# A change to a kernel

A Trainium2 kernel in Tile for eight cores. Each change is traced through the code before it is run; then its result is given, and at the end why.

## The inputs

From the reference program:

~~~python
kernel_name = 'mk_conv_seq_d2_conv_nchw128_4f1c5e'
~~~

The reference program's inputs, by name, type and shape, before any split over the cores:

~~~text
x: bfloat16 [4, 128, 64, 64]
L0_conv_norm_w: bfloat16 [128]
L0_conv_norm_b: bfloat16 [128]
L0_conv_qkv_w: bfloat16 [384, 128]
L0_conv_qkv_b: bfloat16 [384]
L0_conv_proj_w: bfloat16 [128, 128]
L0_conv_proj_b: bfloat16 [128]
L1_conv_w1: bfloat16 [128, 128, 3, 3]
L1_conv_g1: bfloat16 [128]
L1_conv_b1: bfloat16 [128]
L1_conv_w_off: bfloat16 [18, 128, 3, 3]
L1_conv_b_off: bfloat16 [18]
L1_conv_w2: bfloat16 [128, 128, 3, 3]
L1_conv_g2: bfloat16 [128]
L1_conv_b2: bfloat16 [128]
~~~

## The kernel

This version passes the check below.

~~~python
import numpy as np
import ml_dtypes
import concourse.bass as bass
import concourse.tile as tile
from concourse import mybir
from concourse.libnrt import get_dma_mask_from_physical
from concourse.replica_groups import CoreAddress, logical_to_physical_core_id
BF = mybir.dt.bfloat16
F32 = mybir.dt.float32
ACT = mybir.ActivationFunctionType
ALU = mybir.AluOpType
AX = mybir.AxisListType
ET = mybir.EngineType
GROUPS = [list(range(8))]
NARMS = 512
SCHEDULE = """
PT9:V hy00 hx00 PT3:V PT4:V hx01 hy01 hy11 hp00 PT12:V PT2:V hp01 G0e:SS PT11:V G0b:SVSS PT7:V PT5:S PT13:V
G0d:SVSS PT6:V PT0:V G0c:VSSS PT1:V PT14:V G0a:SSVV hx11 PT15:V PT10:V s3_2:S s7_2:S s1_1:V s0_1:S s3_0:V
s3_1:S s2_0:S s2_1:V s0_2:S s2_2:S s0_0:V s7_1:S s1_2:V s1_0:S s6_1:V s4_0:S hy10 hp11 hx10 c0_0 s5_0:V s5_2:S
s4_1:V s6_0:S s6_2:S c0_1 hp10 s4_2:S G1c:SVSV s7_0:S s5_1:S c0_2 G1b:SVSV G1e:SV PT8:V G1d:SVSS c1_0 G1a:SVVS
c1_1 c1_2 s10_1:S s13_2:V s14_2:S s8_0:V s11_2:S s9_1:S s8_1:V s9_2:S s10_2:S s11_1:V s9_0:S s15_1:V s10_0:S
s11_0:V s8_2:S s15_0:S s15_2:S s14_1:V s13_1:S s13_0:V s14_0:V fa s12_0:S s12_1:V c2_0 c2_1 s12_2:S c2_2 c3_4
c3_3
"""
def input_shard_spec():
    return {"x": (("core_a", "core_b"), None, None, None)}
def _consts():
    ident = np.eye(128, dtype=np.float32)
    E = np.zeros((128, 176), np.float32)
    E8 = np.zeros((128, 176), np.float32)
    sel = np.zeros((128, 4, 128), np.float32)
    for t in range(4):
        for m in range(32):
            if m < 25:
                E[32 * t + m, 60 + (m // 5) * 14 + m % 5] = 1.0
            k = 7 * t + m - 25
            if m >= 25 and k < 25:
                E8[32 * t + m, 60 + (k // 5) * 14 + k % 5] = 1.0
            for j in range(2):
                for ax in range(2):
                    if m < 25:
                        tap, shift = 4 * j + t, m
                    elif j == 0 and k < 25:
                        tap, shift = 8, k
                    else:
                        tap, shift = None, None
                    for ch in range(4):
                        if tap is None:
                            sel[32 * ch + 18, 2 * j + ax, 32 * t + m] = 5.0
                        else:
                            sel[32 * ch + 9 * ax + tap, 2 * j + ax, 32 * t + m] = 1.0
                            sel[32 * ch + 18, 2 * j + ax, 32 * t + m] = -((shift // 5 if ax == 0 else shift % 5) - 2)
    cb = np.concatenate([ident, E, E8, sel.reshape(128, 512)], axis=1).astype(ml_dtypes.bfloat16)
    grp = np.zeros((128, 128), np.float32)
    for g in range(32):
        grp[4 * g:4 * g + 4, 4 * g:4 * g + 4] = 0.25
    one18 = np.zeros((128, 2), np.float32)
    one18[18::32, 0] = 1.0
    pick = np.zeros((128, 3), np.float32)
    pick[0:16:2, 0] = -0.125
    pick[1:16:2, 1] = 0.125
    pick[0:16:2, 2] = 0.125
    cf = np.concatenate([grp * 0.75, one18, ident, pick], axis=1).astype(np.float32)
    pos = np.zeros((2, 32, 2048), np.float32)
    n = np.arange(2048)
    for hh in range(2):
        pos[hh, 18] = 1.0
        pos[hh, 19] = 32 * hh + n // 64
        pos[hh, 20] = n % 64
    seld = np.zeros((32, 18, 128), np.float32)
    p = np.arange(128)
    for t in range(9):
        for ax in range(2):
            seld[9 * ax + t, 2 * t + ax] = 1.0
            seld[19 + ax, 2 * t + ax] = 1.0
            seld[18, 2 * t + ax] = (t % 3 - 1 - p % 64) if ax else (t // 3 - 1 - p // 64)
    mask = np.zeros((2, 128, 2), np.float32)
    mask[1, :, 0] = 1.0
    mask[0, :, 1] = 1.0
    return cb, cf, mask, pos, seld
def kernel(tc, ins, outs):
    nc = tc.nc
    out = outs[0]
    x = ins["x"]
    V, S, T, G = nc.vector, nc.scalar, nc.tensor, nc.gpsimd
    cb_np, cf_np, mask_np, pos_np, seld_np = _consts()
    cb_d = nc.inline_tensor(cb_np, name="constb")
    cf_d = nc.inline_tensor(cf_np, name="constf")
    mk_d = nc.inline_tensor(mask_np, name="constm")
    pos_d = nc.inline_tensor(pos_np, name="constp")
    seld_d = nc.inline_tensor(seld_np, name="consts")
    from contextlib import ExitStack
    es = ExitStack()
    with es:
        P1 = es.enter_context(tc.sbuf_pool(name="persist", bufs=1))
        st_pool = es.enter_context(tc.sbuf_pool(name="small", bufs=1))
        ats = ExitStack()
        AT = ats.enter_context(tc.sbuf_pool(name="attn", bufs=1))
        x2 = x.rearrange("b c h w -> (b c) (h w)")
        mh = P1.tile([128, 1], F32, name="mh")
        V.memset(mh[:], -0.5)
        warm = P1.tile([128, 1], F32, name="warm")
        S.activation(warm[:], mh[:], ACT.Exp)
        xs = AT.tile([128, 4096], BF, name="xs")
        for i in range(4):
            nc.sync.dma_start(out=xs[:, i * 1024:(i + 1) * 1024], in_=x2[:, i * 1024:(i + 1) * 1024])
        cb = P1.tile([128, 992], BF, name="cb")
        nc.scalar.dma_start(out=cb[:, 0:128], in_=cb_d[:, 0:128])
        wqkv = P1.tile([128, 3, 128], BF, name="wqkv")
        nc.scalar.dma_start(out=wqkv[:], in_=ins["L0_conv_qkv_w"].rearrange("(t d) c -> d t c", t=3))
        cf = P1.tile([128, 261], F32, name="cf")
        nc.scalar.dma_start(out=cf[:], in_=cf_d[:, :])
        wp = P1.tile([128, 128], BF, name="wp")
        nc.scalar.dma_start(out=wp[:], in_=ins["L0_conv_proj_w"][:, :])
        vec = P1.tile([128, 10], BF, name="vec")
        vnames = ["L0_conv_norm_w", "L0_conv_norm_b", None, None, None, "L0_conv_proj_b",
                  "L1_conv_g1", "L1_conv_b1", "L1_conv_g2", "L1_conv_b2"]
        nc.gpsimd.dma_start(out=vec[:, 0:1], in_=ins["L0_conv_norm_w"].rearrange("(c o) -> c o", o=1))
        nc.gpsimd.dma_start(out=vec[:, 1:2], in_=ins["L0_conv_norm_b"].rearrange("(c o) -> c o", o=1))
        nc.gpsimd.dma_start(out=vec[:, 2:5], in_=ins["L0_conv_qkv_b"].rearrange("(t d) -> d t", t=3))
        pid = nc.partition_id()
        h = pid % 2
        partner = nc.s_assert_within(pid + 1 - 2 * h, 0, 7)
        xq = AT.tile([128, 2048], BF, name="xq")
        nc.sync.dma_start(out=xq[:], in_=x2[:, bass.ds(h * 2048, 2048)])
        w1n = AT.tile([128, 128, 9], BF, name="w1n")
        nc.sync.dma_start(out=w1n[:], in_=ins["L1_conv_w1"].rearrange("o c a b -> o c (a b)"))
        w2n = AT.tile([128, 128, 9], BF, name="w2n")
        nc.sync.dma_start(out=w2n[:], in_=ins["L1_conv_w2"].rearrange("o c a b -> o c (a b)"))
        won = AT.tile([18, 128, 9], BF, name="won")
        nc.sync.dma_start(out=won[:], in_=ins["L1_conv_w_off"].rearrange("o c a b -> o c (a b)"))
        nc.sync.dma_start(out=cb[:, 128:992], in_=cb_d[:, 128:992])
        for i, n in enumerate(vnames):
            if n and i >= 5:
                nc.sync.dma_start(out=vec[:, i:i + 1], in_=ins[n].rearrange("(c o) -> c o", o=1))
        mk = P1.tile([128, 2], F32, name="mk")
        nc.sync.dma_start(out=mk[:], in_=mk_d[bass.ds(h, 1), :, :].rearrange("o p f -> (o p) f"))
        boff = P1.tile([128, 1], BF, name="boff")
        G.memset(boff[:], 0.0)
        for i in range(4):
            nc.sync.dma_start(out=boff[32 * i:32 * i + 18, :], in_=ins["L1_conv_b_off"].rearrange("(c o) -> c o", o=1))
        ident = cb[:, 0:128]
        Em = cb[:, 128:304]
        Em8 = cb[:, 304:480]
        sel = cb[:, 480:992].rearrange("p (j m) -> p j m", j=4)
        grp = cf[:, 0:128]
        idf = cf[:, 130:258]
        pick = cf[0:16, 258:261]
        def smalls(n, f=1, dt=F32, p=128):
            return st_pool.tile([p, f], dt, name=n)
        xT = AT.tile([128, 32, 130], BF, name="xT")
        G.memset(xT[:, :, 128:130], 1.0)
        one = P1.tile([128, 1], F32, name="one")
        G.memset(one[:], 1.0)
        yp = P1.tile([128, 34, 66], BF, name="yp")
        G.memset(yp[:], 0.0)
        o1 = P1.tile([128, 38, 70], BF, name="o1")
        G.memset(o1[:], 0.0)
        w1T = P1.tile([128, 9, 128], BF, name="w1T")
        w2T = P1.tile([128, 9, 128], BF, name="w2T")
        woT = P1.tile([128, 9, 32], BF, name="woT")
        G.memset(woT[:], 0.0)
        qq = AT.tile([128, 2048], BF, name="qq")
        Wf = P1.tile([128, 128], BF, name="Wf")
        fb = P1.tile([128, 1], F32, name="fb")
        EPS = 1e-5
        ybnd = P1.tile([128, 2, 64], BF, name="ybnd")
        yrcv = P1.tile([128, 8, 2, 64], BF, name="yrcv")
        z1 = AT.tile([128, 32, 64], BF, name="z1")
        pay = AT.tile([128, 384], BF, name="pay")
        rcv = AT.tile([128, 8, 384], BF, name="rcv")
        hal = AT.tile([128, 2, 192], BF, name="hal")
        bn1 = smalls("bn1", 30)
        def dummies(n, pool, name):
            pd = pool.tile([128, 512], F32, name=name)
            for _ in range(n):
                T.matmul(pd[:], ident, xs[:, 0:512], start=True, stop=True)
        def bn_moments(tag, bns, st=None):
            mv = smalls(tag + "mv", 2)
            if st is None:
                st = smalls(tag + "st", 3)
            V.bn_aggr(mv[:], bns[:])
            V.tensor_scalar(mv[:, 1:2], mv[:, 1:2], EPS, None, ALU.add)
            V.tensor_copy(st[:, 0:1], mv[:, 0:1])
            V.tensor_scalar(st[:, 2:3], mv[:, 0:1], -0.125, None, ALU.mult)
            V.scalar_tensor_tensor(st[:, 1:2], mv[:, 0:1], mv[:, 0:1], mv[:, 1:2], ALU.mult, ALU.add)
            alls = st_pool.tile([128, 8, st.shape[1]], F32, name=tag + "all")
            return st, alls
        def bn_affine(tag, alls, gcol, bcol):
            sm = smalls(tag + "sm", alls.shape[2])
            V.tensor_reduce(sm[:], alls[:].rearrange("p r f -> p f r"), axis=AX.X, op=ALU.add)
            nm = sm[:, 2:3]
            nv = smalls(tag + "nv")
            V.scalar_tensor_tensor(nv[:], sm[:, 0:1], nm, sm[:, 1:2], ALU.mult, ALU.add)
            rr = smalls(tag + "rr")
            G.tensor_tensor(rr[:], nv[:], mh[:], ALU.pow)
            aa = smalls(tag + "aa")
            V.tensor_tensor(aa[:], rr[:], vecf[:, gcol:gcol + 1], ALU.mult)
            bb = smalls(tag + "bb")
            V.scalar_tensor_tensor(bb[:], nm, aa[:], vecf[:, bcol:bcol + 1], ALU.mult, ALU.add)
            return aa, bb, sm
        with tc.psum_pool(name="ps", bufs=4) as psS, tc.psum_pool(name="pacc", bufs=2) as psA, \
                tc.sbuf_pool(name="pT", bufs=4) as pTp, tc.sbuf_pool(name="ox", bufs=2) as oxp, \
                tc.manual_schedule(engines={ET.PE, ET.Activation, ET.DVE}):
            vecf = P1.tile([128, 10], F32, name="vecf")
            def tokens(g):
                pt = psS.tile([128, 8, 128], BF, name="ps")
                for i in range(8):
                    kt = g * 8 + i
                    T.transpose(pt[:, i, :], xs[:, kt * 128:(kt + 1) * 128], ident)
                return lambda eng: eng(xT[:, g * 8:(g + 1) * 8, 0:128], pt[:])
            def conv_weights(k):
                wn, wT, m = ((w1n, w1T, 128), (w2n, w2T, 128), (won, woT, 18))[k // 3]
                t0 = 3 * (k % 3)
                pt = psS.tile([128, 3, 128], BF, name="ps")
                for t in range(3):
                    T.transpose(pt[:, t, 0:m], wn[:, :, t0 + t], ident[0:m, 0:m])
                return lambda eng: eng(wT[:, t0:t0 + 3, 0:m], pt[:, :, 0:m])
            bn = smalls("bn", 36)
            sums = smalls("sums", 4)
            junk = AT.tile([128, 512], BF, name="junk")
            dv, av = 0, 0
            for i in range(8):
                sl = xs[:, i * 512:(i + 1) * 512]
                if i in (1, 3):
                    S.activation(junk[:], sl, ACT.Copy, accum_out=sums[:, av:av + 1])
                    S.activation(junk[:], sl, ACT.Square, accum_out=sums[:, 2 + av:3 + av])
                    av += 1
                else:
                    V.bn_stats(bn[:, dv * 6:(dv + 1) * 6], sl)
                    dv += 1
            ev = tokens(0)
            setup = psA.tile([128, 2, 512], F32, name="acc")
            pA = setup[:, 0, :].rearrange("p (a b) -> p a b", a=4)
            gp = setup[:, 1, :]
            T.matmul(pA[:, 0, :], wqkv[:, 0, :], wqkv[:, 1, :], start=True, stop=True)
            pw = psS.tile([128, 128], BF, name="ps")
            T.transpose(pw[:], wp[:], ident)
            ev1 = tokens(1)
            ev(S.copy)
            At = smalls("At", 128, BF)
            S.mul(At[:], pA[:, 0, :], -1.0)
            wpT = smalls("wpT", 128, BF)
            S.copy(wpT[:], pw[:])
            T.matmul(pA[:, 1, :], wqkv[:, 2, :], wpT[:], start=True, stop=True)
            Wpv = smalls("Wpv", 128, BF)
            S.mul(Wpv[:], pA[:, 1, :], -1.0)
            ev1(S.copy)
            ev2 = tokens(2)
            dummies(2, psS, "ps")
            mv = smalls("mv", 2)
            s3 = smalls("s3", 2)
            V.tensor_reduce(s3[:], sums[:].rearrange("p (a b) -> p a b", a=2), axis=AX.X, op=ALU.add)
            V.bn_aggr(mv[:], bn[:])
            ms = smalls("ms", 3)
            V.tensor_scalar(s3[:], s3[:], 1.0 / 3072.0, None, ALU.mult)
            V.tensor_scalar(s3[:, 1:2], s3[:, 1:2], EPS / 0.75, None, ALU.add)
            V.tensor_tensor(ms[:, 0:1], mv[:, 0:1], s3[:, 0:1], ALU.add)
            V.tensor_tensor(s3[:, 1:2], mv[:, 1:2], s3[:, 1:2], ALU.add)
            V.scalar_tensor_tensor(ms[:, 1:2], mv[:, 0:1], mv[:, 0:1], s3[:, 1:2], ALU.mult, ALU.add)
            V.tensor_scalar(ms[:, 2:3], ms[:, 0:1], -1.0, None, ALU.mult)
            T.matmul(gp[:, 0:3], grp, ms[:], start=True, stop=True)
            gs = smalls("gs", 3)
            V.tensor_copy(gs[:], gp[:, 0:3])
            nv = smalls("nv")
            V.scalar_tensor_tensor(nv[:], gs[:, 0:1], gs[:, 2:3], gs[:, 1:2], ALU.mult, ALU.add)
            rs = smalls("rs")
            G.tensor_tensor(rs[:], nv[:], mh[:], ALU.pow)
            V.tensor_copy(vecf[:, 0:5], vec[:, 0:5])
            a0 = smalls("a0")
            V.tensor_tensor(a0[:], rs[:], vecf[:, 0:1], ALU.mult)
            Ata = smalls("Ata", 128, BF)
            V.tensor_scalar(Ata[:], pA[:, 0, :], a0[:], None, ALU.mult)
            nb0 = smalls("nb0", 1, BF)
            V.scalar_tensor_tensor(nb0[:], gs[:, 0:1], a0[:], vecf[:, 1:2], ALU.mult, ALU.subtract)
            a0s = smalls("a0s")
            V.tensor_scalar(a0s[:], a0[:], 128.0 ** -0.5, None, ALU.mult)
            for k in range(5):
                conv_weights(k)(S.copy)
            def queries(i):
                pQ = psS.tile([128, 512], F32, name="ps")
                T.matmul(pQ[:], Ata[:], xq[:, i * 512:(i + 1) * 512], start=True, stop=True)
                return lambda: V.tensor_scalar(qq[:, i * 512:(i + 1) * 512], pQ[:], a0s[:], qb[:], ALU.mult, ALU.add)
            q0 = queries(0)
            T.matmul(gp[:, 3:4], At[:], nb0[:], start=True, stop=False)
            T.matmul(gp[:, 3:4], wqkv[:, 1, :], vec[:, 2:3], start=False, stop=True)
            dummies(5, psS, "ps")
            qb = smalls("qb")
            V.tensor_scalar(qb[:], gp[:, 3:4], a0s[:], None, ALU.mult)
            q0()
            ev2(V.tensor_copy)
            ORDER = (0, 3, 2, 1)
            pTs, accs, post = {}, {}, {}
            def s_step(i):
                kt, q0 = i % 32, ORDER[i // 32] * 512
                ps = psS.tile([128, 512], F32, name="ps")
                T.matmul(ps[:], xs[:, kt * 128:(kt + 1) * 128], qq[:, q0:q0 + 512], start=True, stop=True)
                pT = pTp.tile([128, 512], BF, name="pT")
                S.activation(pT[:], ps[:], ACT.Exp)
                pTs[i] = pT
            def av_step(i):
                kt, n = i % 32, i // 32
                if kt == 0:
                    accs[n] = psA.tile([128, 2, 512], F32, name="acc")
                for qt in range(4):
                    T.matmul(accs[n][:, qt // 2, (qt % 2) * 129:(qt % 2) * 129 + 129],
                             pTs[i][:, qt * 128:(qt + 1) * 128], xT[:, kt, 0:129],
                             start=(kt == 0 and qt % 2 == 0), stop=(kt == 31), skip_group_check=True)
            rcs = smalls("rcs", 16)
            def normalise(n):
                acc = accs[n]
                rc = rcs[:, 4 * n:4 * n + 4]
                ox = oxp.tile([128, 4, 128], BF, name="ox")
                for qt in range(4):
                    c0 = (qt % 2) * 129
                    V.reciprocal(rc[:, qt:qt + 1], acc[:, qt // 2, c0 + 128:c0 + 129])
                for qt in range(4):
                    c0 = (qt % 2) * 129
                    if n == 3 and qt % 2:
                        S.activation(ox[:, qt, :], acc[:, qt // 2, c0:c0 + 128], ACT.Copy, scale=rc[:, qt:qt + 1])
                    else:
                        V.tensor_scalar(ox[:, qt, :], acc[:, qt // 2, c0:c0 + 128], rc[:, qt:qt + 1], None, ALU.mult)
                post[n] = ox
            def untoken(n):
                po = psS.tile([128, 512], BF, name="ps")
                for qt in range(4):
                    T.transpose(po[:, qt * 128:(qt + 1) * 128], post[n][:, qt, :], ident)
                oxT = oxp.tile([128, 512], BF, name="oxT")
                V.tensor_copy(oxT[:], po[:])
                post[n] = oxT
            def project(n):
                qi = ORDER[n]
                pj = psS.tile([128, 512], F32, name="ps")
                T.matmul(pj[:], Wf[:], post[n][:], start=True, stop=True)
                yv = yp[:, 1 + 8 * qi:9 + 8 * qi, 1:65]
                V.scalar_tensor_tensor(yv, pj[:].rearrange("p (r c) -> p r c", c=64), fb[:],
                                       xq[:, qi * 512:(qi + 1) * 512].rearrange("p (r c) -> p r c", c=64), ALU.add, ALU.add)
            def weights_f():
                V.tensor_scalar(Wf[:], pA[:, 1, :], a0[:], None, ALU.mult)
                V.tensor_copy(vecf[:, 5:10], vec[:, 5:10])
                for g in (6, 8):
                    V.tensor_scalar(vecf[:, g:g + 1], vecf[:, g:g + 1], 8.0 ** 0.5, None, ALU.mult)
                T.matmul(gp[:, 4:5], Wpv[:], nb0[:], start=True, stop=False)
                T.matmul(gp[:, 4:5], wpT[:], vec[:, 4:5], start=False, stop=True)
                V.tensor_tensor(fb[:], gp[:, 4:5], vecf[:, 5:6], ALU.add)
            s_step(0)
            s_step(1)
            weights_f()
            for i in range(2, 130):
                if i < 128:
                    s_step(i)
                av_step(i - 2)
                if i == 8:
                    tokens(3)(V.tensor_copy)
                if i in (12, 15, 18):
                    queries({12: 3, 15: 2, 18: 1}[i])()
                if i in (45, 48, 51, 54):
                    conv_weights((i - 45) // 3 + 5)(V.tensor_copy)
                n = (i - 33) // 32
                if n >= 0 and n < 4:
                    k = (i - 33) % 32
                    if k == 0:
                        normalise(n)
                    if n < 3 and k == 5:
                        untoken(n)
                    if n < 3 and k == 8:
                        project(n)
                    if n == 1 and k == 9:
                        V.tensor_copy(ybnd[:, 0, :], yp[:, 1, 1:65])
                        V.tensor_copy(ybnd[:, 1, :], yp[:, 32, 1:65])
                        with tc.collective(replica_groups=GROUPS, shared_outs=[yrcv[:]], sems=1) as cc:
                            inc = cc.remote_dma_broadcast_einops(
                                yrcv[:].rearrange("p r a b -> p r (a b)"), ybnd[:].rearrange("p a b -> p (a b)"),
                                remote_sem=cc.sems[0], repeat="R p f -> S p R f")
                            cc.wait_inc(cc.sems[0], inc, acquire=[yrcv[:]])
                    if n == 2 and k == 20:
                        for (r, e, m) in ((0, 1, 0), (33, 0, 1)):
                            V.tensor_scalar(yp[:, r, 1:65], yrcv[:, bass.ds(partner, 1), e, :].rearrange("p o f -> p (o f)"),
                                            mk[:, m:m + 1], None, ALU.mult)
                        bofff = P1.tile([128, 1], F32, name="bofff")
                        V.tensor_tensor(bofff[:], boff[:], cf[:, 128:129], ALU.add)
            pzs = {(3, None): psA.tile([128, 2, 512], F32, name="acc")}
            def conv1_taps(ch, dxs, first, last, half=None):
                key = (ch, half)
                if first and ch != 3:
                    pzs[key] = psA.tile([128, 2, 512], F32, name="acc") if ch == 0 else psS.tile([128, 512], F32, name="ps")
                nr = 8 if half is None else 4
                row = 8 * ch + (4 if half else 0)
                pz = pzs[key][:, 0, :] if ch in (0, 3) else pzs[key][:, 0:64 * nr]
                for dx in dxs:
                    for dy in range(3):
                        T.matmul(pz, w1T[:, 3 * dx + dy, :], yp[:, row + dx:row + dx + nr, dy:dy + 64],
                                 start=(first and dx == dxs[0] and dy == 0), stop=(last and dx == dxs[-1] and dy == 2))
                if last:
                    n = {3: 0, 0: 1, 2: 2, 1: 3}[ch] + (1 if half else 0)
                    V.bn_stats(bn1[:, n * 6:(n + 1) * 6], pz)
                    S.copy(z1[:, row:row + nr, :], pz.rearrange("p (r c) -> p r c", c=64))
            conv1_taps(3, (0, 1, 2), True, True)
            untoken(3)
            conv1_taps(0, (0, 1), True, False)
            project(3)
            conv1_taps(2, (1, 2), True, False)
            conv1_taps(0, (2,), False, True)
            V.tensor_copy(pay[:, 0:192], z1[:, 0:3, :].rearrange("p a b -> p (a b)"))
            V.tensor_copy(pay[:, 192:384], z1[:, 29:32, :].rearrange("p a b -> p (a b)"))
            conv1_taps(2, (0,), False, True)
            conv1_taps(1, (0, 1, 2), True, True, 0)
            conv1_taps(1, (0, 1, 2), True, True, 1)
            row1, all1 = bn_moments("n1", bn1)
            with tc.collective(replica_groups=GROUPS, shared_outs=[rcv[:], all1[:]], sems=2) as cc:
                inc2 = cc.remote_dma_broadcast_einops(rcv[:], pay[:], remote_sem=cc.sems[1], repeat="R p f -> S p R f")
                inc = cc.remote_dma_broadcast_einops(all1[:], row1[:], remote_sem=cc.sems[0], repeat="R p f -> S p R f")
                cc.wait_inc(cc.sems[0], inc, acquire=[all1[:]])
                cc.wait_inc(cc.sems[1], inc2, acquire=[rcv[:]])
            dummies(6, psS, "ps")
            a1, b1, _ = bn_affine("n1", all1, 6, 7)
            dummies(10, psS, "ps")
            G.tensor_copy(hal[:, 0], rcv[:, bass.ds(partner, 1), 192:384].rearrange("p o f -> p (o f)"))
            G.tensor_copy(hal[:, 1], rcv[:, bass.ds(partner, 1), 0:192].rearrange("p o f -> p (o f)"))
            o1p = P1.tile([128, 8, 38, 14], BF, name="o1p")
            def panels(r0, r1):
                w = o1[:, r0:r1, 0:14]
                src = bass.AP(w.tensor, w.offset, [w.ap[0], [8, 8], [70, r1 - r0], [1, 14]])
                V.tensor_copy(o1p[:, :, r0:r1, :], src)
            NA = 12
            S.activation(o1[:, 3:3 + NA, 3:67], z1[:, 0:NA, :], ACT.Relu, bias=b1[:], scale=a1[:])
            ht = AT.tile([128, 2, 192], BF, name="ht")
            zt = AT.tile([128, 32 - NA, 64], BF, name="zt")
            V.tensor_scalar(zt[:], z1[:, NA:32, :], a1[:], b1[:], ALU.mult, ALU.add)
            V.tensor_scalar(o1[:, 3 + NA:35, 3:67], zt[:], 0.0, None, ALU.max)
            V.tensor_scalar(ht[:], hal[:], a1[:], b1[:], ALU.mult, ALU.add)
            for (r, e) in ((0, 0), (35, 1)):
                V.tensor_scalar(o1[:, r:r + 3, 3:67], ht[:, e, :].rearrange("p (a b) -> p a b", b=64),
                                0.0, mk[:, e:e + 1], ALU.max, ALU.mult)
            panels(0, 14)
            panels(14, 38)
        ats.close()
        AG = es.enter_context(tc.sbuf_pool(name="agp", bufs=1))
        ag = AG.tile([128, 8, 2, 1024], BF, name="ag")
        cvs = ExitStack()
        CV = cvs.enter_context(tc.sbuf_pool(name="cv", bufs=1))
        off = P1.tile([128, 512], BF, name="off")
        PT = CV.tile([112, 128, 128], BF, name="PT")
        wgt = CV.tile([128, 2, 2048], BF, name="wgt")
        Gs = CV.tile([112, 2, 9, 2, 8, 64], BF, name="Gs")
        smp = CV.tile([128, 16, 9, 2, 64], BF, name="smp")
        z2s = CV.tile([128, 2048], F32, name="z2s")
        bn2 = smalls("bn2", 30)
        fin = P1.tile([128, 2, 1024], BF, name="fin")
        engines = []
        def evac(dst, src):
            (V.tensor_copy if engines.pop(0) == "V" else S.copy)(dst, src)
        with tc.psum_pool(name="bk", bufs=7) as bk, tc.psum_pool(name="bk2", bufs=1) as bk2, tc.sbuf_pool(name="hat", bufs=2) as hp, \
                tc.manual_schedule(engines={ET.PE, ET.Activation, ET.DVE}):
            for k in range(2):
                pz = bk.tile([128, 512], F32, name="bk")
                for i in range(9):
                    for ch in range(4):
                        dx, dy = ((1, 2, 0) if ch == 0 else (1, 0, 2))[i // 3], i % 3
                        r0 = 2 + 8 * ch + 4 * k + dx
                        T.matmul(pz[32 * ch:32 * ch + 32, 0:256], woT[:, 3 * dx + dy, :], o1[:, r0:r0 + 4, 2 + dy:66 + dy],
                                 start=(i == 0), stop=(i == 8))
                if k:
                    V.tensor_scalar(off[:, 256:512], pz[:, 0:256], bofff[:], None, ALU.add)
                else:
                    S.activation(off[:, 0:256], pz[:, 0:256], ACT.Identity, bias=bofff[:])
            lim = CV.tile([128, 2, 512], BF, name="lim")
            G.tensor_scalar(lim[:, 0], off[:], 2.0, None, ALU.is_le)
            G.tensor_scalar(lim[:, 1], off[:], -2.0, None, ALU.is_ge)
            G.tensor_tensor(lim[:, 0], lim[:, 0], lim[:, 1], ALU.mult)
            den = smalls("den", 32)
            G.tensor_scalar(den[:, 0:16], rcs[:], 1e25, None, ALU.is_le)
            G.tensor_scalar(den[:, 16:32], rcs[:], 1e-30, None, ALU.is_ge)
            okc = smalls("okc", 2)
            okf = smalls("okf", 1)
            def flags():
                V.tensor_reduce(okc[:, 0:1], lim[:, 0], axis=AX.X, op=ALU.min)
                V.tensor_reduce(okc[:, 1:2], den[:], axis=AX.X, op=ALU.min)
                V.tensor_tensor(okf[:], okc[:, 0:1], okc[:, 1:2], ALU.mult)
                V.tensor_scalar(row2[:, 3:4], okf[:], -1.0, 1.0, ALU.mult, ALU.add)
            row2 = smalls("row2", 4)
            def patches(R):
                pt = bk.tile([112, 8, 128], BF, name="bk")
                for i in range(8):
                    T.transpose(pt[:, i, :], o1p[:, i, 2 * R:2 * R + 8, :].rearrange("p r c -> p (r c)"), ident)
                evac(PT[:, 8 * R:8 * R + 8, :], pt[:])
            hb = {}
            def hat_abs(H, j, ax):
                hb[H, j, ax] = hp.tile([128, 1024], BF, name="hb%d" % ax)
                phs = []
                for ch in (2 * H, 2 * H + 1):
                    ph = bk.tile([128, 512], F32, name="bk")
                    T.matmul(ph[:], sel[32 * ch:32 * ch + 32, 2 * j + ax, :],
                             off[32 * ch:32 * ch + 32, :], start=True, stop=True)
                    phs.append(ph)
                for i in range(2):
                    S.activation(hb[H, j, ax][:, i * 512:(i + 1) * 512], phs[i][:], ACT.Abs)
            def hat_prod(H, j):
                for ax in range(2):
                    V.tensor_scalar(hb[H, j, ax][:], hb[H, j, ax][:], 1.0, -1.0, ALU.min, ALU.add)
                V.tensor_tensor(wgt[:, j, 1024 * H:1024 * H + 1024], hb[H, j, 0][:], hb[H, j, 1][:], ALU.mult)
            def weights(H, taps, avals):
                pgs = {(t, a): bk.tile([112, 8, 64], F32, name="bk") for a in avals for t in taps}
                for b in range(8):
                    for (t, a), pg in pgs.items():
                        tl = t % 4
                        sh = (a + t // 3) * 14 + b + t % 3
                        rows = slice(0, 128) if t == 8 else slice(32 * tl, 32 * tl + 32)
                        em = Em8 if t == 8 else Em
                        wv = wgt[rows, 0 if t == 8 else t // 4, :].rearrange("p (R a C b) -> p a b R C", a=2, b=8, C=8)
                        T.matmul(pg[:, b, :], em[rows, 60 - sh:60 - sh + 112], wv[:, a, b, 8 * H:8 * H + 8],
                                 start=True, stop=True)
                for (t, a), pg in pgs.items():
                    evac(Gs[:, H, t, a], pg[:])
            def sample(R, c0, nb):
                H = R // 8
                pb = bk.tile([128, 512], F32, name="bk")
                for i in range(nb):
                    blk = R * 8 + c0 + i
                    T.matmul(pb[:, i * 144:(i + 1) * 144], PT[:, blk, :], Gs[:, H, :, :, :, blk - 64 * H],
                             start=True, stop=True)
                evac(smp[:, R, :, :, 8 * c0:8 * (c0 + nb)].rearrange("p t a (i b) -> p (t a) i b", b=8),
                     pb[:, 0:nb * 144].rearrange("p (i ta b) -> p ta i b", i=nb, b=8))
            pzs = {}
            def conv2(ch, t0, t1, half=None):
                key = (ch, half)
                if t0 == 0:
                    pzs[key] = bk.tile([128, 512], F32, name="bk") if ch == 3 else bk2.tile([128, 512], F32, name="bk2")
                nr = 4 if half is None else 2
                r0 = 4 * ch + (2 if half else 0)
                pz = pzs[key][:, 0:128 * nr]
                for t in range(t0, t1):
                    T.matmul(pz.rearrange("p (R f) -> p R f", R=nr), w2T[:, t, :],
                             smp[:, r0:r0 + nr, t].rearrange("p R a c -> p R (a c)"), start=(t == 0), stop=(t == 8))
                if t1 == 9:
                    n = ch + (1 if half else 0)
                    V.bn_stats(bn2[:, n * 6:(n + 1) * 6], pz)
                    S.copy(z2s[:, r0 * 128:(r0 + nr) * 128], pz)
            T4, T8 = (0, 1, 2, 3), (4, 5, 6, 7)
            def step(u):
                u, engs = (u + ":").split(":")[:2]
                engines.extend(engs)
                k, v = u[0], u[1:]
                if k == "P":
                    patches(int(v[1:]))
                elif k == "s":
                    R, c = v.split("_")
                    sample(int(R), 3 * int(c), (3, 3, 2)[int(c)])
                elif k == "h":
                    if v[0] == "p":
                        hat_prod(int(v[1]), int(v[2]))
                    else:
                        hat_abs(int(v[1]), int(v[2]), "xy".index(v[0]))
                elif k == "G":
                    taps, av = {"a": (T4, (0,)), "b": (T4, (1,)), "c": (T8, (0,)), "d": (T8, (1,)), "e": ((8,), (0, 1))}[v[1]]
                    weights(int(v[0]), taps, av)
                elif k == "c":
                    ch, p = int(v[0]), int(v[2])
                    if p < 3:
                        conv2(ch, 3 * p, 3 * p + 3)
                    else:
                        conv2(ch, 0, 9, p - 3)
                elif k == "w":
                    T.matmul(bk.tile([128, 512], F32, name="bk")[:], ident, cb[:, 128:640], start=True, stop=True)
                elif u == "fa":
                    flags()
                else:
                    raise ValueError(u)
                assert not engines
            for u in SCHEDULE.split():
                step(u)
        with tc.psum_pool(name="pst2", bufs=1) as pst, tc.manual_schedule(engines={ET.Activation, ET.DVE}):
            row2, all2 = bn_moments("n2", bn2, row2)
            with tc.collective(replica_groups=GROUPS, shared_outs=[all2[:]], sems=1) as cc:
                inc = cc.remote_dma_broadcast_einops(all2[:], row2[:], remote_sem=cc.sems[0], repeat="R p f -> S p R f")
                cc.wait_inc(cc.sems[0], inc, acquire=[all2[:]])
            a2, b2, sm2 = bn_affine("n2", all2, 8, 9)
            def yc(ch):
                return yp[:, 1 + 8 * ch:9 + 8 * ch, 1:65]
            def zc(ch):
                return z2s[:, ch * 512:(ch + 1) * 512]
            def fc(ch):
                return fin[:, ch // 2, (ch % 2) * 512:(ch % 2) * 512 + 512]
            def rows(ap):
                return ap.rearrange("p (r c) -> p r c", c=64)
            V.scalar_tensor_tensor(rows(zc(0)), rows(zc(0)), a2[:], yc(0), ALU.mult, ALU.add)
            V.tensor_scalar(fc(0), zc(0), b2[:], 0.0, ALU.add, ALU.max)
            for ch in (1, 2, 3):
                S.activation(fc(ch), zc(ch), ACT.Identity, bias=b2[:], scale=a2[:])
                V.tensor_tensor(rows(fc(ch)), rows(fc(ch)), yc(ch), ALU.add)
                V.tensor_scalar(fc(ch), fc(ch), 0.0, None, ALU.max)
            pfl = pst.tile([128, 512], F32, name="pst")
            T.matmul(pfl[0:1, 0:1], sm2[:, 3:4], one[:], start=True, stop=True)
            badi = smalls("badi", 1, mybir.dt.int32, 1)
            V.tensor_copy(badi[:], pfl[0:1, 0:1])
        cvs.close()
        ow = out.rearrange("b c (h r) w -> b h c (r w)", h=2)
        ov = out.rearrange("b c (h q r) w -> b h q c (r w)", h=2, q=2)
        o4 = out.rearrange("b c (h q r) w -> b h q c (r w)", h=2, q=4)
        with tc.collective(replica_groups=GROUPS, shared_outs=[ag[:]], sems=14) as cc:
            for arm in tc.SwitchCoreId([ET.Pool, ET.SP, ET.Activation], n=NARMS):
                r = arm.logical % 8
                first = arm.logical - r
                cores = {k: logical_to_physical_core_id(first + k, arm.pa.node_id) for k in range(8)}
                root = CoreAddress.from_physical(cores[0])
                masks = {k: get_dma_mask_from_physical(cores[k], cores[0]) for k in range(1, 8)}
                if r:
                    for q in range(2):
                        cc.remote_dma(ag[:, r, q], fin[:, q], remote_sem=cc.sems[2 * r - 2 + q], pid=root.pnc,
                                      routing_id=root.rid, dma_engine_mask=masks[r])
                else:
                    for p in range(4):
                        (nc.scalar if p in (0, 3) else nc.sync).dma_start(
                            out=o4[0, 0, p], in_=fin[:, p // 2, (p % 2) * 512:(p % 2) * 512 + 512])
                    cc.wait_entry_barrier(synchronizes=[])
                    for q in range(2):
                        for k in range(1, 8):
                            cc.wait_inc(cc.sems[2 * k - 2 + q], bin(masks[k]).count("1"), acquire=[ag[:, k, q]])
                    for q in range(2):
                        for k in range(1, 8):
                            (nc.sync if bin(masks[k]).count("1") == 16 else nc.scalar).dma_start(
                                out=ov[k // 2, k % 2, q], in_=ag[:, k, q])
        bad = nc.values_load(badi[0:1, 0:1], min_val=0, max_val=65535,
                             skip_runtime_bounds_check_because="a count of flagged rows, used only in a comparison")
        with tc.If(bad > 0, preferred_fallthrough_block=False):
            sl = ExitStack()
            SB = sl.enter_context(tc.sbuf_pool(name="slow", bufs=1))
            W2 = sl.enter_context(tc.sbuf_pool(name="slow2", bufs=2))
            PS = sl.enter_context(tc.psum_pool(name="slowps", bufs=2))
            PA = sl.enter_context(tc.psum_pool(name="slowacc", bufs=2))
            def gather(src):
                with tc.collective(replica_groups=GROUPS, stream="exact", shared_outs=[ag[:]], sems=1) as cc:
                    inc = cc.remote_dma_broadcast_einops(agf, src, remote_sem=cc.sems[0], repeat="R p f -> S p R f")
                    cc.wait_inc(cc.sems[0], inc, acquire=[ag[:]])
            agf = ag[:].rearrange("p r q f -> p r (q f)")
            img = SB.tile([128, 66, 66], BF, name="img")
            win = SB.tile([128, 34, 66], BF, name="win")
            V.memset(img[:], 0.0)
            even = nc.s_assert_within(pid - h, 0, 6)
            def image(half):
                return agf[:, bass.ds(even + half, 1), :].rearrange("p o (r c) -> p (o r) c", c=64)
            xf = SB.tile([128, 4096], BF, name="xf")
            nc.sync.dma_start(out=xf[:], in_=x2[:, :])
            xo = SB.tile([128, 2048], BF, name="xo")
            nc.sync.dma_start(out=xo[:], in_=x2[:, bass.ds(h * 2048, 2048)])
            xt = SB.tile([128, 32, 130], BF, name="xt")
            V.memset(xt[:, :, 128:130], 1.0)
            for kt in range(32):
                pt = PS.tile([128, 128], BF, name="s")
                T.transpose(pt[:], xf[:, kt * 128:(kt + 1) * 128], ident)
                V.tensor_copy(xt[:, kt, 0:128], pt[:])
            qs = SB.tile([128, 2048], BF, name="qs")
            for i in range(4):
                pQ = PS.tile([128, 512], F32, name="s")
                T.matmul(pQ[:], Ata[:], xo[:, i * 512:(i + 1) * 512], start=True, stop=True)
                V.tensor_scalar(qs[:, i * 512:(i + 1) * 512], pQ[:], a0s[:], qb[:], ALU.mult, ALU.add)
            yl = SB.tile([128, 2048], BF, name="yl")
            with tc.For_i(0, 2048, 128) as q0:
                qt = SB.tile([128, 128], BF, name="qt")
                V.tensor_copy(qt[:], qs[:, bass.ds(q0, 128)])
                mx = SB.tile([128, 8], F32, name="mx")
                for kc in range(8):
                    ps = PS.tile([128, 512], F32, name="s")
                    T.matmul(ps[:], qt[:], xf[:, kc * 512:(kc + 1) * 512], start=True, stop=True)
                    V.tensor_reduce(mx[:, kc:kc + 1], ps[:], axis=AX.X, op=ALU.max)
                nm = SB.tile([128, 1], F32, name="nm")
                V.tensor_reduce(nm[:], mx[:], axis=AX.X, op=ALU.max)
                V.tensor_scalar(nm[:], nm[:], -1.0, None, ALU.mult)
                acc = PA.tile([128, 512], F32, name="a")
                for kc in range(8):
                    ps = PS.tile([128, 512], F32, name="s")
                    T.matmul(ps[:], qt[:], xf[:, kc * 512:(kc + 1) * 512], start=True, stop=True)
                    pe = W2.tile([128, 512], BF, name="pe")
                    S.activation(pe[:], ps[:], ACT.Exp, bias=nm[:])
                    for i in range(4):
                        pt = PS.tile([128, 128], BF, name="s")
                        T.transpose(pt[:], pe[:, i * 128:(i + 1) * 128], ident)
                        pT = W2.tile([128, 128], BF, name="pTs")
                        V.tensor_copy(pT[:], pt[:])
                        kt = 4 * kc + i
                        T.matmul(acc[:, 0:129], pT[:], xt[:, kt, 0:129], start=(kt == 0), stop=(kt == 31))
                rc = SB.tile([128, 1], F32, name="rcs")
                V.reciprocal(rc[:], acc[:, 128:129])
                ox = SB.tile([128, 128], BF, name="oxs")
                V.tensor_scalar(ox[:], acc[:, 0:128], rc[:], None, ALU.mult)
                pt = PS.tile([128, 128], BF, name="s")
                T.transpose(pt[:], ox[:], ident)
                oxT = SB.tile([128, 128], BF, name="oxTs")
                V.tensor_copy(oxT[:], pt[:])
                pj = PS.tile([128, 128], F32, name="s")
                T.matmul(pj[:], Wf[:], oxT[:], start=True, stop=True)
                V.scalar_tensor_tensor(yl[:, bass.ds(q0, 128)], pj[:], fb[:], xo[:, bass.ds(q0, 128)], ALU.add, ALU.add)
            def window():
                V.tensor_copy(win[:], img[:, bass.ds(h * 32, 34), :])
            gather(yl[:])
            for half in range(2):
                V.tensor_copy(img[:, 1 + 32 * half:33 + 32 * half, 1:65], image(half))
            window()
            def stats(tag, zs, gcol, bcol):
                bns = SB.tile([128, 24], F32, name=tag + "bns")
                for ch in range(4):
                    V.bn_stats(bns[:, ch * 6:(ch + 1) * 6], zs[:, ch * 512:(ch + 1) * 512])
                row, allr = bn_moments(tag, bns)
                with tc.collective(replica_groups=GROUPS, stream="exact", shared_outs=[allr[:]], sems=1) as cc:
                    inc = cc.remote_dma_broadcast_einops(allr[:], row[:], remote_sem=cc.sems[0], repeat="R p f -> S p R f")
                    cc.wait_inc(cc.sems[0], inc, acquire=[allr[:]])
                return bn_affine(tag, allr, gcol, bcol)[:2]
            zs = SB.tile([128, 2048], F32, name="zs")
            zb = SB.tile([128, 2048], BF, name="zb")
            for ch in range(4):
                pz = PS.tile([128, 512], F32, name="s")
                for t in range(9):
                    T.matmul(pz[:], w1T[:, t, :], win[:, 8 * ch + t // 3:8 * ch + t // 3 + 8, t % 3:t % 3 + 64],
                             start=(t == 0), stop=(t == 8))
                V.tensor_copy(zs[:, ch * 512:(ch + 1) * 512], pz[:])
            a1s, b1s = stats("s1", zs, 6, 7)
            V.tensor_copy(zb[:], zs[:])
            gather(zb[:])
            for half in range(2):
                S.activation(img[:, 1 + 32 * half:33 + 32 * half, 1:65], image(half), ACT.Relu, bias=b1s[:], scale=a1s[:])
            window()
            oT = SB.tile([128, 32, 128], BF, name="oT")
            flat = xf
            V.tensor_copy(flat[:].rearrange("p (r c) -> p r c", c=64), img[:, 1:65, 1:65])
            for kt in range(32):
                pt = PS.tile([128, 128], BF, name="s")
                T.transpose(pt[:], flat[:, kt * 128:(kt + 1) * 128], ident)
                V.tensor_copy(oT[:, kt, :], pt[:])
            rhs = SB.tile([32, 2048], F32, name="rhs")
            nc.sync.dma_start(out=rhs[:], in_=pos_d[bass.ds(h, 1), :, :].rearrange("o p f -> (o p) f"))
            for ch in range(4):
                pz = PS.tile([128, 512], F32, name="s")
                for t in range(9):
                    T.matmul(pz[0:32, :], woT[:, t, :], win[:, 8 * ch + t // 3:8 * ch + t // 3 + 8, t % 3:t % 3 + 64],
                             start=(t == 0), stop=(t == 8))
                V.tensor_scalar(rhs[0:18, ch * 512:(ch + 1) * 512], pz[0:18, :], bofff[0:18, :], None, ALU.add)
            sd = SB.tile([32, 18, 128], F32, name="sd")
            nc.sync.dma_start(out=sd[:], in_=seld_d[:, :, :])
            sm = SB.tile([128, 9 * 2048], BF, name="sm")
            with tc.For_i(0, 9, 1) as t:
                sx = SB.tile([32, 2, 128], F32, name="sx")
                V.tensor_copy(sx[:], sd[:, bass.ds(2 * t, 2), :])
                for ch in range(4):
                    cs = slice(ch * 512, (ch + 1) * 512)
                    pu = PS.tile([128, 512], F32, name="s")
                    T.matmul(pu[:], sx[:, 0, :], rhs[:, cs], start=True, stop=True)
                    ux = SB.tile([128, 512], F32, name="ux")
                    V.tensor_copy(ux[:], pu[:])
                    pu = PS.tile([128, 512], F32, name="s")
                    T.matmul(pu[:], sx[:, 1, :], rhs[:, cs], start=True, stop=True)
                    hy = SB.tile([128, 512], F32, name="hy")
                    S.activation(hy[:], pu[:], ACT.Abs)
                    V.tensor_scalar(hy[:], hy[:], 1.0, -1.0, ALU.min, ALU.add)
                    acc = PA.tile([128, 512], F32, name="a")
                    for kt in range(32):
                        hx = W2.tile([128, 512], F32, name="hx")
                        V.tensor_scalar(hx[:], ux[:], -2.0 * kt, None, ALU.add)
                        S.activation(hx[:], hx[:], ACT.Abs)
                        V.tensor_scalar(hx[:], hx[:], 1.0, -1.0, ALU.min, ALU.add)
                        wt = W2.tile([128, 512], BF, name="wt")
                        V.tensor_tensor(wt[:], hx[:], hy[:], ALU.mult)
                        T.matmul(acc[:], oT[:, kt, :], wt[:], start=(kt == 0), stop=(kt == 31))
                    V.tensor_copy(sm[:, bass.ds(t * 2048 + ch * 512, 512)], acc[:])
            for ch in range(4):
                pz = PS.tile([128, 512], F32, name="s")
                for t in range(9):
                    T.matmul(pz[:], w2T[:, t, :], sm[:, t * 2048 + ch * 512:t * 2048 + ch * 512 + 512],
                             start=(t == 0), stop=(t == 8))
                V.tensor_copy(zs[:, ch * 512:(ch + 1) * 512], pz[:])
            a2s, b2s = stats("s2", zs, 8, 9)
            V.scalar_tensor_tensor(zs[:], zs[:], a2s[:], yl[:], ALU.mult, ALU.add)
            S.activation(zb[:], zs[:], ACT.Relu, bias=b2s[:])
            gather(zb[:])
            for r in range(8):
                nc.sync.dma_start(out=ow[r // 2, r % 2], in_=agf[:, r, :])
            sl.close()
~~~

## The check

Each version is built for the chip and then run in the instruction-level simulator with its race detector on. The run must end, and the outputs must be finite and agree with the reference within bounds. A version can fail by a data race, a semaphore race, a deadlock, NaN or inf, wrong values, a read of memory that it has not written, or a refusal by the build. The simulator fills memory that was never written with NaN and refuses most reads of bytes that still belong to an earlier tile. Tile gives a tile its slot at its first write; tiles of one tag take their slots in the order in which the code first writes them, while other ready work may be reordered; a deadlock over slots is found when the kernel is built.

## Change 1, to the kernel above

~~~diff
--- before.py
+++ after.py
@@ -13,8 +13,9 @@
 ET = mybir.EngineType
 GROUPS = [list(range(8))]
 NARMS = 512
+EARLY = 5
 SCHEDULE = """
-PT9:V hy00 hx00 PT3:V PT4:V hx01 hy01 hy11 hp00 PT12:V PT2:V hp01 G0e:SS PT11:V G0b:SVSS PT7:V PT5:S PT13:V
+hx00 hy00 PT9:V PT3:V PT4:V hx01 hy01 hy11 hp00 PT12:V PT2:V hp01 G0e:SS PT11:V G0b:SVSS PT7:V PT5:S PT13:V
 G0d:SVSS PT6:V PT0:V G0c:VSSS PT1:V PT14:V G0a:SSVV hx11 PT15:V PT10:V s3_2:S s7_2:S s1_1:V s0_1:S s3_0:V
 s3_1:S s2_0:S s2_1:V s0_2:S s2_2:S s0_0:V s7_1:S s1_2:V s1_0:S s6_1:V s4_0:S hy10 hp11 hx10 c0_0 s5_0:V s5_2:S
 s4_1:V s6_0:S s6_2:S c0_1 hp10 s4_2:S G1c:SVSV s7_0:S s5_1:S c0_2 G1b:SVSV G1e:SV PT8:V G1d:SVSS c1_0 G1a:SVVS
@@ -452,22 +453,6 @@
             (V.tensor_copy if engines.pop(0) == "V" else S.copy)(dst, src)
         with tc.psum_pool(name="bk", bufs=7) as bk, tc.psum_pool(name="bk2", bufs=1) as bk2, tc.sbuf_pool(name="hat", bufs=2) as hp, \
                 tc.manual_schedule(engines={ET.PE, ET.Activation, ET.DVE}):
-            for k in range(2):
-                pz = bk.tile([128, 512], F32, name="bk")
-                for i in range(9):
-                    for ch in range(4):
-                        dx, dy = ((1, 2, 0) if ch == 0 else (1, 0, 2))[i // 3], i % 3
-                        r0 = 2 + 8 * ch + 4 * k + dx
-                        T.matmul(pz[32 * ch:32 * ch + 32, 0:256], woT[:, 3 * dx + dy, :], o1[:, r0:r0 + 4, 2 + dy:66 + dy],
-                                 start=(i == 0), stop=(i == 8))
-                if k:
-                    V.tensor_scalar(off[:, 256:512], pz[:, 0:256], bofff[:], None, ALU.add)
-                else:
-                    S.activation(off[:, 0:256], pz[:, 0:256], ACT.Identity, bias=bofff[:])
-            lim = CV.tile([128, 2, 512], BF, name="lim")
-            G.tensor_scalar(lim[:, 0], off[:], 2.0, None, ALU.is_le)
-            G.tensor_scalar(lim[:, 1], off[:], -2.0, None, ALU.is_ge)
-            G.tensor_tensor(lim[:, 0], lim[:, 0], lim[:, 1], ALU.mult)
             den = smalls("den", 32)
             G.tensor_scalar(den[:, 0:16], rcs[:], 1e25, None, ALU.is_le)
             G.tensor_scalar(den[:, 16:32], rcs[:], 1e-30, None, ALU.is_ge)
@@ -488,11 +473,11 @@
             def hat_abs(H, j, ax):
                 hb[H, j, ax] = hp.tile([128, 1024], BF, name="hb%d" % ax)
                 phs = []
-                for ch in (2 * H, 2 * H + 1):
-                    ph = bk.tile([128, 512], F32, name="bk")
-                    T.matmul(ph[:], sel[32 * ch:32 * ch + 32, 2 * j + ax, :],
-                             off[32 * ch:32 * ch + 32, :], start=True, stop=True)
-                    phs.append(ph)
+                for _ in range(2):
+                    phs.append(bk.tile([128, 512], F32, name="bk"))
+                for c in (0, 2, 1, 3):
+                    T.matmul(phs[c // 2][:, (c % 2) * 256:(c % 2) * 256 + 256], sel[32 * c:32 * c + 32, 2 * j + ax, :],
+                             off[32 * c:32 * c + 32, 256 * H:256 * H + 256], start=True, stop=True)
                 for i in range(2):
                     S.activation(hb[H, j, ax][:, i * 512:(i + 1) * 512], phs[i][:], ACT.Abs)
             def hat_prod(H, j):
@@ -567,7 +552,27 @@
                 else:
                     raise ValueError(u)
                 assert not engines
-            for u in SCHEDULE.split():
+            units = SCHEDULE.split()
+            for H in range(2):
+                pz = bk.tile([128, 512], F32, name="bk")
+                for i in range(9):
+                    for c in range(4):
+                        dx, dy = ((1, 2, 0) if (H, c) == (0, 0) else (1, 0, 2))[i // 3], i % 3
+                        r0 = 2 + 16 * H + 4 * c + dx
+                        T.matmul(pz[32 * c:32 * c + 32, 0:256], woT[:, 3 * dx + dy, :], o1[:, r0:r0 + 4, 2 + dy:66 + dy],
+                                 start=(i == 0), stop=(i == 8))
+                    if H and i == EARLY:
+                        step(units.pop(0))
+                        step(units.pop(0))
+                if H:
+                    V.tensor_scalar(off[:, 256:512], pz[:, 0:256], bofff[:], None, ALU.add)
+                else:
+                    S.activation(off[:, 0:256], pz[:, 0:256], ACT.Identity, bias=bofff[:])
+            lim = CV.tile([128, 2, 512], BF, name="lim")
+            G.tensor_scalar(lim[:, 0], off[:], 2.0, None, ALU.is_le)
+            G.tensor_scalar(lim[:, 1], off[:], -2.0, None, ALU.is_ge)
+            G.tensor_tensor(lim[:, 0], lim[:, 0], lim[:, 1], ALU.mult)
+            for u in units:
                 step(u)
         with tc.psum_pool(name="pst2", bufs=1) as pst, tc.manual_schedule(engines={ET.Activation, ET.DVE}):
             row2, all2 = bn_moments("n2", bn2, row2)
~~~

### Trace

1. The hunks in diff order.
 - `EARLY = 5` is added, and `SCHEDULE` begins `hx00 hy00 PT9:V` where it began `PT9:V hy00 hx00`.
 - The offset convolution (two `bk` tiles, writes of `off`) and the `lim` operations leave the head of the block. The `den` operations stay.
 - `hat_abs` takes two `bk` tiles, then issues four K=32, N=256 matmuls for `c in (0, 2, 1, 3)`, where it issued two K=32, N=512 matmuls, one per tile.
 - The offset convolution returns after `step`, with `r0 = 2 + 16 * H + 4 * c + dx`. Two units are popped inside its second pass, and `lim` is computed afterwards.

2. Layout of `off`. Formerly partition block ch, column half k held rows 8ch+4k to 8ch+4k+3. Now block c, half H holds rows 16H+4c to 16H+4c+3. Does the reader agree? `hat_abs` reads `off[32 * c:32 * c + 32, 256 * H:256 * H + 256]` into tile c//2, column (c%2)*256. The activation copies tile i to `hb` columns 512i.
 - H=0, c=0: rows 0-3, columns 0-255.
 - H=0, c=3: rows 12-15, tile 1, columns 256-511, so `hb` 768-1023.
 - H=1, c=2: rows 24-27, `hb` 512-767, and `wgt` at 1024+512 = 1536 = 24*64.
 
 Pixel order is row-major in each case, so `weights` sees the same `wgt` as before. `sel` is filled identically for every 32-row block, and `one18` puts 1.0 at partition 18 of every block, so the permutation of row blocks does no harm.

3. Bounds of the convolution. For H=0, c=0, dx=0, `o1` rows 2 to 5 are read. For H=1, c=3, dx=2, r0=2+16+12+2=32 and rows 32 to 35 are read. `o1` has 38 rows. Columns run from 2+dy to 66+dy, at most 68 of 70. The 32 output rows are covered once, by 2*4*4 rows. The special dx order now holds only for (0,0); each order contains 0, 1 and 2, so the sums are complete.

4. Accumulation groups in `pz`. Four column tiles write partitions 32c to 32c+31 of one bank, each with its own `start=(i == 0)`. The Trainium skill's PSUM page gives the zero region as bank × written quadrants, so the four starts do not clear each other. It also lets different column tiles use one bank at once. The units issued after i=5 write other `bk` tiles, so the open `pz` groups keep their bits.

5. Is `off` written before the early `hx00` and `hy00` read it? Both have H=0 and read columns 0:256. Those are written by `S.activation(off[:, 0:256], ...)` at the end of pass H=0, traced before pass H=1 begins. The later `V.tensor_scalar(off[:, 256:512], ...)` touches other columns. `hy11` reads columns 256:512 and comes from the `units` loop, after that write. Every `h` unit with first digit 1 is likewise after it. The first two units carry no engine letters, so `assert not engines` holds.

6. Slots of `bk`, 7 of them. First writes run: pz(H=0) 1, pz(H=1) 2, `hx00` 3 and 4, `hy00` 5 and 6, `PT9` 7, `PT3` takes a released slot. The first release is pz(H=0), after the Activation write of `off`. `PT4` needs pz(H=1) or another released slot. Its reader, the V write of columns 256:512, waits only on the remaining convolution matmuls, i=6 to 8, which precede `PT9` on PE. The `hx00` and `hy00` activations wait only for their matmuls. No cycle appears.

7. Slots of `hat`, two per tag. `hb0` gets hx00, hx01; `hb1` gets hy00, hy01, then hy11 as the third. The hy11 activation waits for `hp00` to finish reading hy00. `hp00` on V needs hx00 and hy00, both earlier on Activation, and follows evacuations that wait only on PE matmuls issued earlier. No cycle closes.

8. `lim` and `flags`. `G.tensor_scalar(lim[:, 0], off[:], ...)` runs after both halves of `off` are written, and `fa` is late in `units`. G reads SBUF only. `lim` exists in the enclosing scope before `flags` is called. The minimum covers all of `off` whatever its order. Moving `den` ahead is harmless, since `rcs` is complete from the attention block.

9. Banks of the four hat matmuls. With A = phs[0] and B = phs[1], the issue is:
 - c=0: operands at partitions 0-31, A columns 0-255
 - c=2: partitions 64-95, B columns 0-255
 - c=1: partitions 32-63, A columns 256-511
 - c=3: partitions 96-127, B columns 256-511
 
 All have M=128, so each writes all four quadrants of its bank. Each is a single complete group with `start=True, stop=True`. A start of c=1 clears bits that c=0 set, but no later matmul accumulates there, so the values would be right on that count.

10. Can c=0 and c=1 write A at the same time? They lie in row tiles 0 and 32. The Trainium skill's TensorE page says K=32 matmuls in distinct row groups run concurrently, with starts about 4 ns apart. c=2 between them is a third row group, so it is concurrent too and delays c=1 only by another such step. N=256 takes over 100 ns of streaming, so c=0 is still writing A when c=1 begins. Disjoint columns do not help: the PSUM page states that different row tiles may not access one bank at once, that software must synchronise them, and that two such writes into one bank × quadrant raise `PSUM_COLLISION` at four or more columns.

11. Does anything order them? Both are PE instructions into one tile; between two TensorE writes Tile leaves only queue order, which is enough except across row tiles. No other engine's instruction lies between them that c=1 must wait for: the Abs activations come after all four. c=2 and c=3 clash in B in the same way. The order (0, 2, 1, 3) separates adjacent issues but does not make c=1 wait for c=0.

12. Is this new? The removed `hat_abs` gave each ch its own `ph`, so each row tile had its own bank. In `weights`, `pgs` has one tile per (t, a), and one `tl` writes it through all eight b. Between different users of a `bk` slot stands an evacuation. So no bank was shared by two row tiles without an intervening read; the new `hat_abs` is the first such place.

13. Weighing. Indices, `off` coverage, slot order and early reads close. The one fault left is two row tiles writing the same bank unordered, from the first unit `hx00` and repeated in all eight `hat_abs` calls. It does not depend on scheduling, as PE order is fixed. What remains uncertain is whether the race detector follows row tiles at this distance; if it does not, the values come out right. The forecast is a PSUM bank conflict in `hx00`.

Verdict before the run: it fails with a data race (chance of passing: 29 in 100).

### Result

The version failed with a data race.

~~~text
concourse.bass_interp.WorkerRaceCondition: Worker process crashed during simulation: 1 (exit code 1), 2 (exit code 1), 3 (exit code 1), 4 (exit code 1), 5 (exit code 1), 6 (exit code 1), 7 (exit code 1)
Worker 1 raised bass_rust.PsumBankConflict: PSUM bank conflict (core 0): PE WRITE(bk_1716) and the earlier PE WRITE(bk_1716) both use PSUM bank 5, partitions 0-31, and nothing orders them: the earlier instruction is PE instruction #1719 and engine PE is only synchronized with PE instructions through #1669. PSUM collision: two Tensor Engine matmuls from different row tiles (stationary operands at SBUF partitions 0 and 32, tiling mode 32x128) write the same PSUM bank quadrant (partitions 0-127 and 0-127) without ordering. The PE array runs different row tiles of one tiling mode concurrently; on  [cut]
Prior Instruction I-1718 :  PE Matmult wait:S[Activation_88]>=152 out=[dt.float32@bk_1716_set:[[512, 128], [1, 256]]] in=[dt.bfloat16@off_1627_set:[[512, 32], [1, 256]], dt.bfloat16@cb_112_set+480:[[992, 32], [1, 128]]] start_tensor_calc=True stop_tensor_calc=True tile_size=(32, 128) tile_position=(0, 0) ldweights=False  layer=timed_kernel
Current Instruction I-1720 :  PE Matmult out=[dt.float32@bk_1716_set+256:[[512, 128], [1, 256]]] in=[dt.bfloat16@off_1627_set+16384:[[512, 32], [1, 256]], dt.bfloat16@cb_112_set+32224:[[992, 32], [1, 128]]] start_tensor_calc=True stop_tensor_calc=True tile_size=(32, 128) tile_position=(32, 0) ldweights=False  update:S[PE_88]+=27 layer=timed_kernel
Prior Instruction Traceback:
File "kernel.py", line 565, in kernel
step(units.pop(0))
File "kernel.py", line 538, in step
hat_abs(int(v[1]), int(v[2]), "xy".index(v[0]))
File "kernel.py", line 479, in hat_abs
T.matmul(phs[c // 2][:, (c % 2) * 256:(c % 2) * 256 + 256], sel[32 * c:32 * c + 32,
~~~

## Trying a fix

Steps 9 to 11 found it. Both WRITEs to bk_1716 are phs[0] in the popped hx00: I-1718 is c=0, partitions 0, and I-1720 is c=1, partitions 32, output +256. Bank 5 needs a cross-engine wait between these row tiles; the message is cut afterwards.

~~~diff
--- before.py
+++ after.py
@@ -476,9 +476,10 @@
                 for _ in range(2):
                     phs.append(bk.tile([128, 512], F32, name="bk"))
-                for c in (0, 2, 1, 3):
-                    T.matmul(phs[c // 2][:, (c % 2) * 256:(c % 2) * 256 + 256], sel[32 * c:32 * c + 32, 2 * j + ax, :],
-                             off[32 * c:32 * c + 32, 256 * H:256 * H + 256], start=True, stop=True)
-                for i in range(2):
-                    S.activation(hb[H, j, ax][:, i * 512:(i + 1) * 512], phs[i][:], ACT.Abs)
+                for k in range(2):
+                    for c in (k, k + 2):
+                        T.matmul(phs[c // 2][:, k * 256:k * 256 + 256], sel[32 * c:32 * c + 32, 2 * j + ax, :],
+                                 off[32 * c:32 * c + 32, 256 * H:256 * H + 256], start=True, stop=True)
+                    for c in (k, k + 2):
+                        S.activation(hb[H, j, ax][:, c * 256:(c + 1) * 256], phs[c // 2][:, k * 256:k * 256 + 256], ACT.Abs)
             def hat_prod(H, j):
                 for ax in range(2):
~~~

Each bank's first half is read by Abs before the other row tile writes it; same-bank tracking makes that matmul wait despite disjoint columns. Two bk tiles per hat remain, so the early units use six of seven slots with both convolution tiles. The new risk is PE waiting on Activation: in hy11 that Abs waits for hp00, but hp00 needs only earlier work, the Abs of hx00 and hy00 included, so no cycle appears. Four Abs writes still cover 1024 columns. Chance of passing: 87 in 100.

The patched version passed the check.

The run confirms that the wait through `S.activation` satisfies the detector and the build, and that the values stay right; the patched version was not run on a chip. The patch cures the fault in both tiles and keeps the early units and the new `off` layout. It gives up the overlap between the two writers of a tile, and PE now waits for Activation inside each hat, the early ones included. "Bank 5 needs a cross-engine wait" is too strong: separate banks for the row tiles would also do. No other printed place needs mending.

## Why change 1 failed

The rule that decides is on the Trainium skill's PSUM page: different row tiles may not write one bank at once, and software must order them. Before the change each `ch` had its own `ph`, so no such wait was needed. The fault is real on a chip: the page measured error 1004 for such writes at four or more fp32 columns, and here there are 256.

The trace in hindsight. Steps 9 to 11 decided it and hold. The 256 columns take about 107 ns warm, against starts about 4 ns apart. Step 13's doubt whether the detector follows row tiles is settled: it does. The clash of c=2 and c=3 follows from the same lines, but the failing run stopped before reporting it. The patched version keeps the moved convolution, the early units and the new `off` layout, and its pass agrees with steps 2 to 8.

To carry over. When several matmuls with K below 128 (here K=32) are packed into one PSUM bank, check that the writers of a bank quadrant share a row tile or that a wait separates them; disjoint columns and an interleaved issue order are not enough.
